# A change to a kernel

A Trainium2 kernel in raw Bass. Each change is traced through the code before it is run; then its result is given, and at the end why.

## The inputs

From the reference program:

~~~python
kernel_name = 'mk_adj_preln_d2_adj_r2_4a18cd'
_drawn_inputs = setup_inputs
def setup_inputs(seed: int=0):
    np.random.seed(seed)
    _w = jnp.asarray
    def _rec_inputs():
        import jax
        import jax.numpy as jnp
        _gk = jax.random.key(seed)
        x = -0.0005207 + 1.001 * jax.random.normal(jax.random.fold_in(_gk, 1), (2048, 256), jnp.float32)
        _w = (1.0 + jnp.arange(2048, dtype=jnp.float32)) ** (-0.5)
        _w = _w / _w.mean()
        _pij = jnp.clip(0.0078125 * _w[:, None] * _w[None, :], 0.0, 1.0)
        _a = jax.random.uniform(jax.random.fold_in(_gk, 2), (2048, 2048)) < _pij
        _af = _a.astype(jnp.float32)
        adj = _af
        return (x, adj)
    x, adj = _rec_inputs()
    def _L0_gnn_setup():
        import jax, jax.numpy as jnp
        import numpy as np
        N = 2048
        INPUT_DIM = 256
        KEY_DIM = 64
        OUT_DIM = 256
        N_HEADS = 8
        IDENTITY_BIAS = 0.01
        MASK_VAL = 1e+16
        def _xavier(key, shape, gain=np.sqrt(2.0)):
            std = gain * np.sqrt(2.0 / (shape[-2] + shape[-1]))
            return jax.random.normal(key, shape, dtype=jnp.float32) * np.float32(std)
        key = jax.random.key(seed)
        kx, ka, kk, kq, kv, ko = jax.random.split(key, 6)
        node_matrix = jax.random.normal(kx, (N, INPUT_DIM), dtype=jnp.float32)
        adjacency_matrix = jax.random.bernoulli(ka, 0.01, (N, N)).astype(jnp.float32)
        Wks = _xavier(kk, (N_HEADS, INPUT_DIM, KEY_DIM))
        Wqs = _xavier(kq, (N_HEADS, INPUT_DIM, KEY_DIM))
        Wvs = _xavier(kv, (N_HEADS, INPUT_DIM, KEY_DIM))
        Wo = _xavier(ko, (N_HEADS, KEY_DIM, OUT_DIM))
        return {'node_matrix': node_matrix, 'adjacency_matrix': adjacency_matrix, 'Wks': Wks, 'Wqs': Wqs, 'Wvs': Wvs, 'Wo': Wo}
    _L0_gnn_all = _L0_gnn_setup()
    _L0_gnn_in = {k: v for k, v in _L0_gnn_all.items() if k in ('Wks', 'Wqs', 'Wvs', 'Wo')}
    del _L0_gnn_all
    def _L1_gnn_setup():
        import jax, jax.numpy as jnp
        import numpy as np
        EPS = 1e-08
        key = jax.random.key(seed)
        k1, k2, k3, k4 = jax.random.split(key, 4)
        N, IN, OUT = (4096, 256, 256)
        x = jax.random.normal(k1, (N, IN), dtype=jnp.float32)
        adj = jax.random.uniform(k2, (N, N), dtype=jnp.float32)
        W = jax.random.normal(k3, (OUT, IN), dtype=jnp.float32) * (1.0 / np.sqrt(IN))
        b = jax.random.normal(k4, (OUT,), dtype=jnp.float32) * 0.01
        return {'x': x, 'adj': adj, 'W': W, 'b': b}
    _L1_gnn_all = _L1_gnn_setup()
    _L1_gnn_in = {k: v for k, v in _L1_gnn_all.items() if k in ('W', 'b')}
    del _L1_gnn_all
    return {'x': x, 'adj': adj, 'L0_gnn_Wks': _L0_gnn_in['Wks'], 'L0_gnn_Wqs': _L0_gnn_in['Wqs'], 'L0_gnn_Wvs': _L0_gnn_in['Wvs'], 'L0_gnn_Wo': _L0_gnn_in['Wo'], 'L1_gnn_W': _L1_gnn_in['W'], 'L1_gnn_b': _L1_gnn_in['b']}
def setup_inputs(seed=0):
    import zlib
    import numpy as np
    out = dict(_drawn_inputs(seed))
    spreads = {}
    factors = {'L1_gnn_b': 8.0}
    for name, (base, spread) in spreads.items():
        noise = np.random.default_rng([zlib.crc32(name.encode()), seed]).standard_normal(out[name].shape)
        drawn = base * np.exp(spread * noise) if base else spread * noise
        out[name] = jnp.asarray(drawn.astype(out[name].dtype))
    for name, factor in factors.items():
        out[name] = (out[name] * factor).astype(out[name].dtype)
    return out
~~~

## The kernel

This version passes the check below. Parts that the changes do not touch are left out, as marked.

~~~python
import concourse.bass as bass
from concourse import mybir
from contextlib import ExitStack
LAG = 3
LAG_BUFS = 4
LEAD = 3
PIECES = (1.3, 1.3, 0.65, 0.65)
AHEAD = (1.3, 7.8, 14.3, 20.8)
SPACING = 0.99
def place_jobs(jobs, steps):
    places, at = [], 0.0
    for _ in range(steps):
# ... lines 13 to 17 left out
    for n, job in enumerate(jobs):
# ... lines 19 to 34 left out
def adj_preln_kernel(nc, x, adj, Wks, Wqs, Wvs, Wo, W1, b1, out):
    fp32 = mybir.dt.float32
    fp16 = mybir.dt.float16
# ... lines 38 to 40 left out
    N, D = x.shape
    H, _, KD = Wqs.shape
    P = 128
    NT = N // P
    KT = D // P
    HK = H * KD
    CT = HK // P
    QB = 512
    NB = N // QB
    TB = QB // P
    MP = NT // 2
    ST = NB * MP
    HALF = 1024
    LN_EPS, DEG_EPS = 1e-5, 1e-8
    BIG = float(2 ** 53)
    MASK_STEP, DIAG_EPS = mask_constants()
    WS = 64.0
    VW = 2 * KD + 1
    JOBS = aux_jobs(NB, TB, N // HALF)
    NJ = len(JOBS) + 1
    POS = {job: i for i, job in enumerate(JOBS)}
    CROW_LAST = ("crow", NB // 2 - 1)
    PERIOD = JOBS[:LEAD] + [CROW_LAST] + JOBS[LEAD:]
    def job(h, kind, i):
        if (kind, i) == CROW_LAST:
            return (h + 1) * NJ + (LEAD - 1 if not (isinstance(h, int) and h == H - 1) else -1)
        n = POS[(kind, i)]
        if isinstance(h, int) and h == 0:
# ... lines 69 to 74 stand in the diff
        lo, hi = jobs[0], jobs[-1] + 1
        if JOBS[lo - 1][0] == "crow" and lo > 0:
            lo -= 1
        if JOBS[hi - 1:hi] and t == NT:
            hi = len(JOBS)
        mine = JOBS[lo:hi]
# ... lines 81 to 84 left out
    def lo_count(h, s):
        mine = sum(pool_step(k) for k in range(s + 1))
        total = sum(pool_step(k) for k in range(ST))
        return h * (ST - total) + (s + 1 - mine), h * total + mine
# ... lines 89 to 91 left out
    mask_dram = nc.dram_tensor("mask_rows", (NT, P, N), bf16, kind="Internal").ap()
    ctx = ExitStack()
    with ctx:
# ... lines 95 to 98 left out
        def sem(name):
            return ctx.enter_context(nc.semaphore(name))
        mask_T = sb("mask_T", [P, NT, N], bf16)
        mask_row = sb("mask_row", [P, 2, N], bf16)
        packs = sb("packs", [P, 2, 4, N], fp16)
        split_hi = sb("split_hi", [P, HALF], fp16)
        split_lo = sb("split_lo", [P, HALF], fp16)
        values = sb("values", [P, 2, NT, VW], fp16)
# ... lines 107 to 109 left out
        work = sb("work", [P, 6 * 1024], fp32)
        heads_out = sb("heads_out", [P, NT, HK], fp32)
        junk = sb("junk", [P, HALF], bf16)
        id32 = sb("id32", [P, P], fp32)
        id16 = sb("id16", [P, P], fp16)
        idb = sb("idb", [P, P], bf16)
# ... lines 116 to 122 left out
        stats = sb("stats", [P, NT, 6], fp32)
        mv = sb("mv", [P, NT, 2], fp32)
        ve = sb("ve", [P, NT], fp32)
        root = sb("root", [P, NT], fp32)
        rstd = sb("rstd", [P, NT], fp32)
        newton = sb("newton", [P, NT], fp32)
        shift = sb("shift", [P, NT], fp32)
        deg = sb("deg", [P, NT], fp32)
        deg_root = sb("deg_root", [P, NT], fp32)
        dis = sb("dis", [P, NT], fp32)
        adj_diag = sb("adj_diag", [P, NT], fp32)
# ... lines 134 to 144 left out
        heads_flat = heads_out[:, :, :].rearrange("p t c -> p (t c)")
        rows_in = heads_flat[:, 0:NA * N].rearrange("p (b m) -> p b m", b=NA)
        wv_in = heads_flat[:, NA * N:NA * N + KT * HK].rearrange("p (t c) -> p t c", t=KT)
        NM = 6
        mask_packs = packs[:, 1, :, :].bitcast(bf16)
        def mask_buf(t):
            return mask_packs[:, t % NM, :] if t % NM < 4 else mask_row[:, t % NM - 4, :]
# ... lines 152 to 155 left out
        wo = late[:, 0:CT * D].rearrange("p (c d) -> p c d", d=D)
        w1_in = late[:, CT * D:(CT + KT) * D].rearrange("p (t d) -> p t d", d=D)
        bias = late[:, (CT + KT) * D:(CT + KT + 1) * D]
        w1T = wv[:, :, :, :].rearrange("p a t c -> p (a t c)").bitcast(fp32)[:, 0:KT * D]\
            .rearrange("p (t d) -> p t d", d=D)
        x2 = packs[:, 0, :, :].rearrange("p a n -> p (a n)").bitcast(fp32)\
# ... lines 162 to 178 stand in the diff
        x_parts = [sem(f"x_parts{i}") for i in range(4)]
        rows_loaded = [sem(f"rows_loaded{i}") for i in range(NA)]
        mask_loaded = [sem(f"mask_loaded{i}") for i in range(2)]
        mask_stored = [sem(f"mask_stored{i}") for i in range(NM)]
        x_again = sem("x_again")
        out_stored = sem("out_stored")
# ... lines 185 to 191 stand in the diff
        norm_done = sem("norm_done")
        tr_done = sem("tr_done")
        tr_hi = sem("tr_hi")
        tr_used = sem("tr_used")
# ... lines 196 to 204 left out
        aux_done = sem("aux_done")
# ... lines 206 to 209 left out
        scores_ready = sem("scores_ready")
        exp_done = sem("exp_done")
        hi_done = sem("hi_done")
        lo_dve = sem("lo_dve")
# ... lines 214 to 222 stand in the diff
        g_hi = sem("g_hi")
        g_ready = sem("g_ready")
        adjT_ready = sem("adjT_ready")
        x2b_ready = sem("x2b_ready")
        agg_done = sem("agg_done")
        agg_ready = sem("agg_ready")
        y_done = sem("y_done")
        y_ready = sem("y_ready")
# ... lines 231 to 233 left out
        def _(sp):
            for i in range(4):
                part = slice(i * NT // 4, (i + 1) * NT // 4)
                sp.dma_start(x_in[:, part, :], x_rows[:, part, :]).then_inc(x_parts[i], 16)
# ... lines 238 to 256 left out
            sp.wait_ge(aux_done, 2 * job(0, "max", 2 * NT - 1) + 2)
            def mask_rows(h):
                for t in range(NT):
                    if t >= 2:
                        sp.wait_ge(aux_done, 2 * job(h, "max", 2 * t - 3) + 2)
                    elif not (isinstance(h, int) and h == 1):
                        sp.wait_ge(aux_done, 2 * job(h - 1, "max", 2 * (NT + t) - 3) + 2)
                    sp.dma_start(mask_row[:, t % 2, :], mask_dram[t]).then_inc(mask_loaded[t % 2], 16)
# ... lines 265 to 268 left out
            sp.wait_ge(scores_ready, (H - 1) * ST)
            sp.dma_start(x2, x_rows).then_inc(x_again, 16)
            sp.wait_ge(aux_done, 2 * job(H - 1, "max", 0) + 2)
            sp.dma_start(wo, Wo.rearrange("h k d -> (h k) d").rearrange("(c p) d -> p c d", p=P))\
                .then_inc(late_loaded, 16)
            sp.dma_start(w1_in, W1.rearrange("(t p) d -> p t d", p=P)).then_inc(late_loaded, 16)
            sp.dma_start(bias, b1.rearrange("(a d) -> a d", a=1).to_broadcast([P, D])).then_inc(late_loaded, 16)
            for t in range(NT):
                sp.wait_ge(y_ready, t + 1)
                sp.dma_start(out_rows[:, t, :], x2[:, t, :]).then_inc(out_stored, 16)
            sp.wait_ge(out_stored, 16 * NT)
        @block.gpsimd
        def _(pool):
            g = nc.gpsimd
            g.memset(id32[:, :], 0.0).then_inc(order_pool, 1)
            g.memset(diag_floor[:, :], -BIG).then_inc(order_pool, 1)
            pool.wait_ge(order_pool, 2)
            g.affine_select(out=id32[:, :], in_=id32[:, :], compare_op=ALU.not_equal, fill=1.0,
                            base=0, pattern=[[-1, P]], channel_multiplier=1).then_inc(consts, 1)
            g.affine_select(out=diag_floor[:, :], in_=diag_floor[:, :], compare_op=ALU.not_equal,
                            fill=DIAG_EPS, base=0, pattern=[[-1, P]], channel_multiplier=1).then_inc(consts, 1)
            pool.wait_ge(consts, 2)
# ... lines 291 to 298 stand in the diff
            masks_stored(pool)
            pool.wait_ge(maskT_filled, NT)
            pool.wait_ge(aux_done, 2 * job(0, "max", 2 * NT - 1) + 2)
            g.memset(packs[64:65, 1, 1, :], -1.0).then_inc(order_pool, 1)
            pool.wait_ge(order_pool, 3)
            low_parts(0)
# ... lines 305 to 311 stand in the diff
                rows = x2[:, b * TB:(b + 1) * TB, :]
                g.tensor_tensor(rows, rows, bias.rearrange("p (o d) -> p o d", o=1).to_broadcast([P, TB, D]),
                                ALU.add).then_inc(x2b_ready, 1)
        @block.scalar
        def _(act):
            a = nc.scalar
            for half in range(2):
                cols = slice(half * NT // 2, (half + 1) * NT // 2)
                act.wait_ge(var_ready, half + 1)
                a.activation(root[:, cols], ve[:, cols], ACT.Sqrt).then_inc(root_ready, 1)
            def raw_mask(t):
                act.wait_ge(rows_loaded[t % NA], 16 * (t // NA + 1))
                if t >= NM:
                    act.wait_ge(mask_stored[t % NM], 16 * (t // NM))
                    act.wait_ge(maskT_filled, t - NM + 1)
                    act.wait_ge(aux_done, 2 * job(0, "max", 2 * (t - NM) + 1) + 2)
                a.activation(mask_buf(t)[:, :], rows_in[:, t % NA, :], ACT.Copy, scale=BIG, bias=-BIG,
                             accum_out=deg[:, t:t + 1]).then_inc(mask_raw, 1)
            def keep_mask_T(t):
                act.wait_ge(maskT_filled, t + 1)
                a.activation(mask_T[:, 0:MP, t * P:(t + 1) * P],
                             sc_bf(t)[:, 0:HALF].rearrange("p (m q) -> p m q", q=P), ACT.Copy).then_inc(maskT_act, 1)
            for t in range(NT):
                if t % 8 == 0:
                    act.wait_ge(rstd_ready, t // 8 + 1)
                last = a.activation(h_in[:, t, :], x_in[:, t, :], ACT.Relu,
                                    bias=shift[:, t:t + 1], scale=rstd[:, t:t + 1])
                if t % 8 == 7:
                    last.then_inc(norm_done, 1)
            for g in range(2 * KT):
                half, t = g // KT, g % KT
                act.wait_ge(tr_done, g + 1)
                a.activation(hT[:, 0, t, half * HALF:(half + 1) * HALF], group_ps(g), ACT.Copy).then_inc(tr_hi, 1)
# ... lines 345 to 351 left out
            def probabilities(h, first):
                for s in range(ST):
                    n = h * ST + s
                    act.wait_ge(scores_ready, n + 1)
                    if not first or s >= 2:
                        ps = s - 2 if s >= 2 else s - 2 + ST
# ... lines 358 to 362 left out
                    a.activation(prob(s), sc_flat(s), ACT.Exp).then_inc(exp_done, 1)
                    if not first or s >= LAG_BUFS:
                        act.wait_ge(pv_done, n - LAG_BUFS + 1)
                    act.wait_ge(exp_done, n + 1)
                    a.activation(prob_hi(s), prob(s), ACT.Copy).then_inc(hi_done, 1)
            probabilities(0, True)
            with act.Fori(0, (H - 2) // 2) as i:
# ... lines 370 to 409 stand in the diff
            chain = {"base": 0, "n": 0}
            def link(ins):
                chain["n"] += 1
                return ins.then_inc(order_dve, 1)
            def settle():
                dve.wait_ge(order_dve, chain["base"] + chain["n"])
            def newton_rsqrt(y, r, value, w):
                link(v.reciprocal(y, r))
                settle()
                link(v.tensor_tensor(w, y, y, ALU.mult))
                settle()
                link(v.tensor_tensor(w, w, value, ALU.mult))
                settle()
                link(v.tensor_scalar(w, w, -0.5, 1.5, ALU.mult, ALU.add))
                settle()
                link(v.tensor_tensor(y, y, w, ALU.mult))
                settle()
# ... lines 427 to 429 left out
            for half in range(2):
                cols = slice(half * NT // 2, (half + 1) * NT // 2)
# ... lines 432 to 439 left out
                v.tensor_scalar(ve[:, cols], mv[:, cols, 1], LN_EPS, None, ALU.add).then_inc(var_ready, 1)
                dve.wait_ge(root_ready, half + 1)
                newton_rsqrt(rstd[:, cols], root[:, cols], ve[:, cols], newton[:, cols])
                v.scalar_tensor_tensor(out=shift[:, cols], in0=mv[:, cols, 0], scalar=-1.0, in1=rstd[:, cols],
                                       op0=ALU.mult, op1=ALU.mult).then_inc(rstd_ready, 1)
            dve.wait_ge(w_loaded, 16 * 3 * KT)
            for src, dst, q in ((wqk_in[:, :, :, 0:KD], wqk[:, :, :, :, 0:KD], True),
                                (wqk_in[:, :, :, KD:2 * KD], wqk[:, :, :, :, KD:2 * KD], False),
                                (wv_in, wv[:, :, :, :], False)):
                scale = WS * KD ** -0.5 if q else WS
# ... lines 450 to 455 left out
            dve.sem_inc(w_split, 1)
            for g in range(2 * KT):
                half, t = g // KT, g % KT
                cols = slice(half * HALF, (half + 1) * HALF)
                dve.wait_ge(tr_hi, g + 1)
                v.tensor_tensor(hT[:, 1, t, cols], group_ps(g), hT[:, 0, t, cols], ALU.subtract).then_inc(tr_used, 1)
            def drain(h, kind, i, par, in_loop, masks_here=False):
# ... lines 463 to 494 left out
                elif kind == "max":
# ... lines 496 to 499 left out
                    for c in range(2):
                        quarter = 2 * half + c
                        dve.wait_ge(aux_ready, 2 * n + 1 + c)
                        if in_loop:
                            dve.sem_inc(max_begun, 1)
                        v.tensor_tensor_reduce(out=junk[:, c * QB:(c + 1) * QB], in0=aux_ps[:, c, :],
                                               in1=rows[:, quarter * QB:(quarter + 1) * QB],
                                               scale=1.0, scalar=-3e38, op0=ALU.add, op1=ALU.max,
                                               accum_out=cmax[:, par, t, quarter:quarter + 1]).then_inc(aux_done, 1)
                    if i % (4 * TB) == 4 * TB - 1:
                        tiles = slice(i // (4 * TB) * 2 * TB, (i // (4 * TB) + 1) * 2 * TB)
                        dve.wait_ge(aux_done, 2 * n + 2)
                        v.tensor_reduce(out=c16[:, par, tiles], in_=cmax[:, par, tiles, :],
                                        axis=mybir.AxisListType.X, op=ALU.max).then_inc(c_ready, 1)
                else:
                    dve.wait_ge(aux_ready, 2 * n + 2)
                    v.tensor_copy(qB(par)[64:65, i * HALF:(i + 1) * HALF], aux_flat[0:1, :]).then_inc(aux_done, 2)
            dve.wait_ge(consts, NC)
            def finish_mask(t):
                blk = mask_buf(t)[:, t * P:(t + 1) * P]
# ... lines 520 to 526 left out
                v.tensor_tensor(blk, blk, diag_floor[:, :], ALU.max).then_inc(mask_built, 1)
# ... lines 528 to 547 left out
            def evacuate(h, b):
                settle()
                link(v.reciprocal(o_rec[:, :], acc[:, :, 2 * KD]))
                link(v.tensor_copy(o_lo[:, :, :], acc[:, :, 0:KD]))
                settle()
                v.tensor_tensor(o_sum[:, :, :], acc[:, :, KD:2 * KD], o_lo[:, :, :], ALU.add).then_inc(acc_used, 1)
                dve.wait_ge(acc_used, NB * h + b + 1)
# ... lines 555 to 560 stand in the diff
                if not first:
                    chain["base"], chain["n"] = LINKS * h + (links0 - 3), 0
                def low(hh, st):
                    if not pool_step(st):
                        dve.wait_ge(hi_done, hh * ST + st + 1)
                        v.tensor_tensor(prob_lo(st), prob(st), prob_hi(st), ALU.subtract).then_inc(lo_dve, 1)
                def drains(slot):
                    for kind, i in at_slot[slot]:
                        if (kind, i) == CROW_LAST:
                            drain(h, kind, i, par, True)
                        elif not last:
# ... lines 572 to 587 stand in the diff
                    want = LINKS - (3 if first else 0)
                    assert chain["n"] - (links0 if first else 0) == want, (chain["n"], want)
            period(0, 0, True, False)
            with dve.Fori(0, (H - 2) // 2) as i:
# ... lines 592 to 655 stand in the diff
            m = nc.tensor
            pe.wait_ge(consts, NC)
            for g in range(2 * KT):
# ... lines 659 to 661 left out
                for u in range(8):
                    last = m.transpose(group_ps(g)[:, u * P:(u + 1) * P], h_in[:, half * 8 + u, t * P:(t + 1) * P],
                                       id32[:, :])
                last.then_inc(tr_done, 1)
            pe.wait_ge(w_split, 1)
            pe.wait_ge(tr_used, 2 * KT)
            TERMS = ((0, 0), (1, 0), (0, 1))
            def fill(h, kind, i, par, in_loop):
                n = job(h, kind, i)
                if kind == "max" and i == 0:
                    pe.wait_ge(packs_ready, 2 * h + 2)
                if kind == "crow":
                    pe.wait_ge(c_ready, NB // 2 * h + i + 1)
                def bank(c):
                    if in_loop or n >= 1:
                        pe.wait_ge(aux_done, 2 * n - 1 + c)
                if kind == "proj":
                    for c in range(2):
                        bank(c)
                        if in_loop:
                            pe.sem_inc(proj_begun, 1)
                        cols = slice(i * HALF + c * QB, i * HALF + (c + 1) * QB)
                        steps = [(t, wp, hp) for t in range(KT) for wp, hp in TERMS]
                        for k, (t, wp, hp) in enumerate(steps):
                            weights = wqk[:, wp, t, :, :].rearrange("p h c -> p (h c)")
                            last = m.matmul(aux_ps[:, c, :], weights[:, bass.ds(h * 2 * KD, 2 * KD)],
                                            hT[:, hp, t, cols], start=(k == 0), stop=(k == len(steps) - 1))
                        last.then_inc(aux_ready, 1)
                elif kind == "value":
                    bank(1)
                    for u in range(NT):
                        steps = [(t, wp, hp) for t in range(KT) for wp, hp in TERMS]
                        for k, (t, wp, hp) in enumerate(steps):
                            last = m.matmul(aux_flat[:, u * KD:(u + 1) * KD], hT[:, hp, t, u * P:(u + 1) * P],
                                            wv[:, wp, t, bass.ds(h * KD, KD)],
                                            start=(k == 0), stop=(k == len(steps) - 1))
                    last.then_inc(aux_ready, 2)
# ... lines 699 to 705 left out
                else:
                    bank(1)
                    for u in range(2 * TB):
                        t = i * 2 * TB + u
                        last = m.matmul(aux_flat[0:1, u * P:(u + 1) * P], c16[:, par, t:t + 1],
                                        id16[:, :], start=True, stop=True)
                    last.then_inc(aux_ready, 2)
            def transpose_mask(t):
# ... lines 714 to 717 left out
                for u in range(NT):
                    last = m.transpose(sc_bf(t)[:, u * P:(u + 1) * P], mask_buf(t)[:, u * P:(u + 1) * P],
                                       idb[:, :])
                last.then_inc(maskT_filled, 1)
# ... lines 722 to 734 left out
            def scores(h, s, par, first, a):
                b, pair = s // MP, s % MP
                if s % (2 * MP) == 0 and a == 0:
                    pe.wait_ge(aux_done, 2 * job(h, "crow", b // 2) + 2)
                if a == 0 and (not first or s >= 2):
                    pe.wait_ge(exp_done, h * ST + s - 1)
# ... lines 741 to 746 left out
                last = m.matmul(dst, mask_id[:, :], mask_T[:, t, q], start=False, stop=True)
                if a == 1:
                    last.then_inc(scores_ready, 1)
            def weigh(h, s, par, first, a):
                b, pair = s // MP, s % MP
# ... lines 752 to 756 left out
                if pair == 0 and a == 0 and not (first and b == 0):
                    pe.wait_ge(acc_used, NB * h + b)
                t = 2 * pair + a
                for u in range(TB):
                    cols = slice(a * QB + u * P, a * QB + (u + 1) * P)
                    m.matmul(acc[:, u, 0:VW], prob_hi(s)[:, cols], values[:, par, t, :],
                             start=(t == 0 and u % 2 == 0), stop=False, skip_group_check=True)
                    last = m.matmul(acc[:, u, KD:VW], prob_lo(s)[:, cols], values[:, par, t, KD:VW],
# ... lines 765 to 770 stand in the diff
                        if (kind, i) == CROW_LAST:
                            fill(h, kind, i, par, True)
                        elif not last:
                            fill(h + 1, kind, i, 1 - par, True)
                for s in range(ST):
# ... lines 776 to 781 stand in the diff
                        elif not first:
                            weigh(h - 1, ST + s - LAG, 1 - par, False, a)
                        fills(4 * s + 2 + a)
            period(0, 0, True, False)
            with pe.Fori(0, (H - 2) // 2) as i:
# ... lines 787 to 795 stand in the diff
                for u in range(KT):
                    last = m.transpose(scores_ps[0][:, 1, t * D + u * P:t * D + (u + 1) * P],
# ... lines 798 to 848 stand in the diff
    for i in range(1024):
        step = 1 + i / 1024
        want = 0.01 / step
# ... lines 852 to 856 left out
        if best is None or miss < best[0]:
# ... lines 858 to 880 left out
~~~

## The check

Each version is built for the chip and then run in the instruction-level simulator with its race detector on. The run must end, and the outputs must be finite and agree with the reference within bounds. A version can fail by a data race, a semaphore race, a deadlock, NaN or inf, wrong values, a read of memory that it has not written, or a refusal by the build. The simulator fills memory that was never written with NaN and refuses most reads of bytes that still belong to an earlier tile.

## Change 1, to the kernel above

~~~diff
--- before.py
+++ after.py
@@ -69,6 +69,15 @@
             return n
         return h * NJ + n - (n < LEAD)
     at_slot = place_jobs(PERIOD, ST)
+    def out_step(t):
+        return MP + LAG + 1 + 2 * t
+    IN_LOOP = (ST - MP - LAG - 1) // 2
+    def out_tile(s):
+        t = (s - out_step(0)) // 2
+        return t if s >= out_step(0) and s % 2 == out_step(0) % 2 and t < NT else None
+    RESTORE = {8: [(0, 0), (0, 1)], 10: [(0, 2), (0, 3)], 20: [(1, 0)], 22: [(1, 1)], 24: [(1, 2)],
+               26: [(1, 3)], 28: [(2, 0)], 30: [(2, 1)]}
+    RESTORE_LATE = [(2, 2), (2, 3)] + [(3, k) for k in range(NT // TB)]
     def head0_jobs(t):
         first = 0 if t == 3 else 2 * (t - 1)
         jobs = [n for n, (kind, i) in enumerate(JOBS) if kind == "max" and first <= i < 2 * t]
@@ -162,17 +171,27 @@
             .rearrange("p (t d) -> p t d", d=D)
         g_split = hT[:, :, :, :].rearrange("p a b n -> p (a b n)")\
             .rearrange("p (t a d) -> p t a d", a=2, d=D)
-        def ot_sb(t): return work[:, 2048 + 512 * (t % 2):2560 + 512 * (t % 2)]
+        wo_parts = mask_row[:, 0, :].bitcast(fp16).rearrange("p (a c d) -> p a c d", a=2, d=D)
+        even_values = values[:, 0, :, :].rearrange("p t c -> p (t c)")
+        def o_parts(t): return even_values[:, 2 * HK * (t % 2):2 * HK * (t % 2 + 1)]
+        def ot_sb(t): return (split_hi if t % 2 == 0 else split_lo)[:, :]
         def g_f(g): return work[:, 1024 * (g % 2):1024 * (g % 2) + 1024]
-        def agg_sb(b): return work[:, 1024 * (b % 2):1024 * (b % 2) + 1024]
+        def agg_sb(b): return work[:, 1024 * b + 2048:1024 * b + 3072]
         scores_ps = [pb(f"scores_ps{i}", [P, 2, QB], fp32) for i in range(2)]
         aux_ps = pb("aux_ps", [P, 2, QB], fp32)
         acc_ps = pb("acc_ps", [P, 2, QB], fp32)
         acc = acc_ps[:, :, :].rearrange("p b (j c) -> p (b j) c", c=QB // 2)
         aux_flat = aux_ps[:, :, :].rearrange("p b c -> p (b c)")
+        acc_flat = acc_ps[:, :, :].rearrange("p b c -> p (b c)")
+        ot_ps = aux_ps[:, 0, :].bitcast(fp16)
+        wo_ps = aux_ps[:, 1, 0:D]
         def sc_flat(i): return scores_ps[i % 2][:, :, :].rearrange("p b c -> p (b c)")
         def group_ps(g):
-            return (sc_flat(0), sc_flat(1), aux_flat, acc_ps[:, :, :].rearrange("p b c -> p (b c)"))[g]
+            return (sc_flat(0), sc_flat(1), aux_flat, acc_flat)[g]
+        def agg_ps(b):
+            return (scores_ps[0], scores_ps[1], aux_ps, acc_ps)[b][:, :, :]
+        def y_ps(t):
+            return scores_ps[t // 2 % 2][:, t % 2, 0:D]
         def sc_bf(i): return sc_flat(i).bitcast(bf16)
         w_loaded = sem("w_loaded")
         late_loaded = sem("late_loaded")
@@ -185,7 +204,6 @@
         consts = sem("consts")
         order_dve = sem("order_dve")
         order_pool = sem("order_pool")
-        order_act = sem("order_act")
         var_ready = sem("var_ready")
         root_ready = sem("root_ready")
         rstd_ready = sem("rstd_ready")
@@ -214,9 +232,13 @@
         lo_pool = sem("lo_pool")
         pv_done = sem("pv_done")
         acc_used = sem("acc_used")
-        heads_done = sem("heads_done")
+        wo_split = sem("wo_split")
+        o_hi_ready = sem("o_hi_ready")
+        o_lo_pool = sem("o_lo_pool")
+        o_lo_dve = sem("o_lo_dve")
         ot_filled = sem("ot_filled")
-        ot_ready = sem("ot_ready")
+        ot_dve = sem("ot_dve")
+        ot_act = sem("ot_act")
         wo_done = sem("wo_done")
         x2_done = sem("x2_done")
         g_norm = sem("g_norm")
@@ -291,8 +313,13 @@
             g.tensor_copy(id16[:, :], id32[:, :]).then_inc(consts, 1)
             g.tensor_copy(idb[:, :], id32[:, :]).then_inc(consts, 1)
             g.tensor_scalar(mask_id[:, :], id32[:, :], MASK_STEP, None, ALU.mult).then_inc(consts, 1)
-            def low_parts(h):
+            def low_parts(h, last=False):
                 for s in range(ST):
+                    t = out_tile(s + 1)
+                    if last and t is not None:
+                        pool.wait_ge(o_hi_ready, t + 1)
+                        g.tensor_tensor(o_parts(t)[:, HK:2 * HK], heads_out[:, t, :], o_parts(t)[:, 0:HK],
+                                        ALU.subtract).then_inc(o_lo_pool, 1)
                     if pool_step(s):
                         pool.wait_ge(hi_done, h * ST + s + 1)
                         g.tensor_tensor(prob_lo(s), prob(s), prob_hi(s), ALU.subtract).then_inc(lo_pool, 1)
@@ -305,7 +332,7 @@
             with pool.Fori(0, (H - 2) // 2) as i:
                 low_parts(2 * i + 1)
                 low_parts(2 * i + 2)
-            low_parts(H - 1)
+            low_parts(H - 1, True)
             pool.wait_ge(late_loaded, 48)
             for b in range(NB):
                 pool.wait_ge(g_norm, b + 1)
@@ -370,40 +397,47 @@
                 probabilities(2 * i + 1, False)
                 probabilities(2 * i + 2, False)
             probabilities(H - 1, False)
+            def keep_heads_T(t):
+                act.wait_ge(ot_filled, t + 1)
+                act.wait_ge(wo_done, t - 1)
+                a.activation(ot_sb(t), ot_ps, ACT.Copy).then_inc(ot_act, 1)
+            def block_roots(n, first, end):
+                cols = slice(first * TB, end * TB)
+                act.wait_ge(var_ready, 4 + n)
+                a.activation(root[:, cols], ve[:, cols], ACT.Sqrt).then_inc(root_ready, 1)
+            def normalise(n, b):
+                act.wait_ge(rstd_ready, 3 + n)
+                if b >= 2:
+                    act.wait_ge(g_ready, b - 1)
+                for u in range(TB):
+                    k = b * TB + u
+                    last = a.activation(g_f(b)[:, u * D:(u + 1) * D], x2[:, k, :], ACT.Relu,
+                                        bias=shift[:, k:k + 1], scale=rstd[:, k:k + 1])
+                last.then_inc(g_norm, 1)
+                act.wait_ge(g_norm, b + 1)
+                a.activation(g_split[:, b * TB:(b + 1) * TB, 0, :],
+                             g_f(b).rearrange("p (t d) -> p t d", d=D), ACT.Copy).then_inc(g_hi, 1)
             act.wait_ge(var_ready, 3)
-            a.activation(deg_root[:, :], dis[:, :], ACT.Sqrt).then_inc(root_ready, 1)
-            act.wait_ge(pv_done, H * ST)
+            a.activation(deg_root[:, :], deg[:, :], ACT.Sqrt).then_inc(root_ready, 1)
+            block_roots(0, 0, 2)
+            keep_heads_T(IN_LOOP)
+            keep_heads_T(IN_LOOP + 1)
             act.wait_ge(w1_tr, 1)
             a.activation(w1T.rearrange("p a b -> p (a b)"), scores_ps[0][:, 1, :], ACT.Copy).then_inc(w1_used, 1)
-            for t in range(NT):
-                act.wait_ge(ot_filled, t + 1)
-                if t >= 2:
-                    act.wait_ge(wo_done, t - 1)
-                a.activation(ot_sb(t), scores_ps[t % 2][:, 0, :], ACT.Copy).then_inc(ot_ready, 1)
-                if t % TB == TB - 1:
-                    b = t // TB
-                    act.wait_ge(var_ready, 4 + b)
-                    a.activation(root[:, b * TB:t + 1], ve[:, b * TB:t + 1], ACT.Sqrt).then_inc(root_ready, 1)
-                if t % TB == 2 and t > TB or t == NT - 1:
-                    for b in ([t // TB - 1] if t < NT - 1 else [NB - 1]):
-                        act.wait_ge(rstd_ready, 3 + b)
-                        if b >= 2:
-                            act.wait_ge(g_ready, b - 1)
-                        for u in range(TB):
-                            k = b * TB + u
-                            last = a.activation(g_f(b)[:, u * D:(u + 1) * D], x2[:, k, :], ACT.Relu,
-                                                bias=shift[:, k:k + 1], scale=rstd[:, k:k + 1])
-                        last.then_inc(g_norm, 1)
-                        act.wait_ge(g_norm, b + 1)
-                        a.activation(g_split[:, b * TB:(b + 1) * TB, 0, :],
-                                     g_f(b).rearrange("p (t d) -> p t d", d=D), ACT.Copy).then_inc(g_hi, 1)
+            act.wait_ge(pv_done, H * ST)
+            normalise(0, 0)
+            keep_heads_T(NT - 4)
+            normalise(0, 1)
+            block_roots(1, 2, 3)
+            keep_heads_T(NT - 3)
+            keep_heads_T(NT - 2)
+            normalise(1, 2)
+            keep_heads_T(NT - 1)
+            block_roots(2, 3, 4)
+            normalise(2, 3)
             for b in range(NB):
                 act.wait_ge(agg_done, b + 1)
-                if b < 2:
-                    act.wait_ge(g_ready, NB)
-                else:
-                    act.wait_ge(y_done, TB * (b - 1))
-                a.activation(agg_sb(b), sc_flat(b), ACT.Copy).then_inc(agg_ready, 1)
+                a.activation(agg_sb(b), agg_ps(b).rearrange("p b c -> p (b c)"), ACT.Copy).then_inc(agg_ready, 1)
         @block.vector
         def _(dve):
             v = nc.vector
@@ -555,6 +589,73 @@
                 link(v.tensor_tensor(heads_out[:, b * TB:(b + 1) * TB, bass.ds(h * KD, KD)], o_sum[:, :, :],
                                      o_rec[:, :].rearrange("p (t o) -> p t o", o=1).to_broadcast([P, TB, KD]),
                                      ALU.mult))
+            def split_heads(t, both):
+                settle()
+                if t >= 2:
+                    dve.wait_ge(ot_filled, t - 1)
+                v.tensor_copy(o_parts(t)[:, 0:HK], heads_out[:, t, :]).then_inc(o_hi_ready, 1)
+                if both:
+                    dve.wait_ge(o_hi_ready, t + 1)
+                    v.tensor_tensor(o_parts(t)[:, HK:2 * HK], heads_out[:, t, :], o_parts(t)[:, 0:HK],
+                                    ALU.subtract).then_inc(o_lo_dve, 1)
+            def keep_heads_T(t):
+                dve.wait_ge(ot_filled, t + 1)
+                if t >= 2:
+                    dve.wait_ge(wo_done, t - 1)
+                v.tensor_copy(ot_sb(t), ot_ps).then_inc(ot_dve, 1)
+            def residual(t):
+                dve.wait_ge(wo_done, t + 1)
+                v.scalar_tensor_tensor(out=x2[:, t, :], in0=wo_ps, scalar=1.0 / WS, in1=x2[:, t, :],
+                                       op0=ALU.mult, op1=ALU.add).then_inc(x2_done, 1)
+                dve.wait_ge(x2_done, t + 1)
+                link(v.bn_stats(stats[:, t, :], x2[:, t, :]))
+                settle()
+                link(v.bn_aggr(mv[:, t, :], stats[:, t, :]))
+            def variances(first, end):
+                cols = slice(first * TB, end * TB)
+                settle()
+                v.tensor_scalar(ve[:, cols], mv[:, cols, 1], LN_EPS, None, ALU.add).then_inc(var_ready, 1)
+            def scales(n, first, end):
+                cols = slice(first * TB, end * TB)
+                dve.wait_ge(root_ready, 4 + n)
+                newton_rsqrt(rstd[:, cols], root[:, cols], ve[:, cols], newton[:, cols])
+                link(v.scalar_tensor_tensor(out=rstd[:, cols], in0=rstd[:, cols], scalar=0.25, in1=dis[:, cols],
+                                            op0=ALU.mult, op1=ALU.mult))
+                settle()
+                v.scalar_tensor_tensor(out=shift[:, cols], in0=mv[:, cols, 0], scalar=-1.0, in1=rstd[:, cols],
+                                       op0=ALU.mult, op1=ALU.mult).then_inc(rstd_ready, 1)
+            def low_g(b):
+                dve.wait_ge(g_hi, b + 1)
+                v.tensor_tensor(g_split[:, b * TB:(b + 1) * TB, 1, :], g_f(b).rearrange("p (t d) -> p t d", d=D),
+                                g_split[:, b * TB:(b + 1) * TB, 0, :], ALU.subtract).then_inc(g_ready, 1)
+            def restore(b, k):
+                if k == 0:
+                    dve.wait_ge(scores_ready, (H - 1) * ST + (b + 1) * MP)
+                part = mask_T[:, k * TB:(k + 1) * TB, b * QB:(b + 1) * QB]
+                link(v.tensor_scalar(part, part, 1.0 / BIG, 1.0, ALU.mult, ALU.add))
+                if k == NT // TB - 1:
+                    settle()
+                    for t in range(b * TB, (b + 1) * TB):
+                        blk = mask_T[:, t, t * P:(t + 1) * P]
+                        v.scalar_tensor_tensor(out=blk, in0=idb[:, :], scalar=adj_diag[:, t:t + 1], in1=blk,
+                                               op0=ALU.mult, op1=ALU.add).then_inc(adjT_ready, 1)
+            def last_head(s):
+                if s == 6:
+                    link(v.tensor_scalar(adj_diag[:, :], adj_diag[:, :], 1.0 / BIG, None, ALU.mult))
+                    link(v.tensor_scalar(deg[:, :], deg[:, :], 1.0 / BIG, float(N), ALU.mult, ALU.add))
+                    settle()
+                    v.tensor_scalar(deg[:, :], deg[:, :], DEG_EPS, None, ALU.add).then_inc(var_ready, 1)
+                if s == 7:
+                    dve.wait_ge(late_loaded, 48)
+                    dve.wait_ge(aux_done, 2 * job(H - 1, "max", 2 * NT - 1) + 2)
+                    hi, lo = (wo_parts[:, a, :, :].rearrange("p c d -> p (c d)") for a in range(2))
+                    flat = wo.rearrange("p c d -> p (c d)")
+                    link(v.tensor_scalar(hi, flat, WS, None, ALU.mult))
+                    settle()
+                    v.scalar_tensor_tensor(out=lo, in0=flat, scalar=WS, in1=hi, op0=ALU.mult,
+                                           op1=ALU.subtract).then_inc(wo_split, 1)
+                for b, k in RESTORE.get(s, ()):
+                    restore(b, k)
             LINKS = 3 * NB + 5
             links0 = chain["n"]
             def period(h, par, first, last):
@@ -572,16 +673,28 @@
                             drain(h + 1, kind, i, 1 - par, True)
                 for s in range(ST):
                     drains(4 * s)
+                    if last:
+                        last_head(s)
                     if s >= 1:
                         low(h, s - 1)
+                    if last and out_tile(s + 1) is not None:
+                        split_heads(out_tile(s + 1), False)
                     drains(4 * s + 1)
                     drains(4 * s + 2)
+                    if last and out_tile(s) is not None:
+                        keep_heads_T(out_tile(s))
                     if (s - LAG) % MP == MP - 1 and s >= LAG:
                         dve.wait_ge(pv_done, h * ST + s - LAG + 1)
                         evacuate(h, (s - LAG) // MP)
                     if s == LAG - 1 and not first:
                         dve.wait_ge(pv_done, h * ST)
                         evacuate(h - 1, NB - 1)
+                    if last and out_tile(s - 1) is not None:
+                        if s == out_step(0) + 1:
+                            dve.wait_ge(x_again, 16)
+                        residual(out_tile(s - 1))
+                        if out_tile(s - 1) == 2 * TB - 1:
+                            variances(0, 2)
                     drains(4 * s + 3)
                 low(h, ST - 1)
                 if not last:
@@ -592,64 +705,38 @@
                 period(2 * i + 1, 1, False, False)
                 period(2 * i + 2, 0, False, False)
             period(H - 1, 1, False, True)
+            split_heads(IN_LOOP + 1, True)
+            dve.wait_ge(root_ready, 3)
+            newton_rsqrt(dis[:, :], deg_root[:, :], deg[:, :], newton[:, :])
+            scales(0, 0, 2)
+            residual(IN_LOOP)
             dve.wait_ge(pv_done, H * ST)
             evacuate(H - 1, NB - 1)
-            settle()
-            dve.sem_inc(heads_done, 1)
-            link(v.tensor_scalar(adj_diag[:, :], adj_diag[:, :], 1.0 / BIG, None, ALU.mult))
-            link(v.tensor_scalar(deg[:, :], deg[:, :], 1.0 / BIG, float(N), ALU.mult, ALU.add))
-            settle()
-            link(v.tensor_scalar(dis[:, :], deg[:, :], DEG_EPS, None, ALU.add))
-            settle()
-            dve.sem_inc(var_ready, 1)
-            for t in range(NT):
-                link(v.tensor_scalar(mask_T[:, t, :], mask_T[:, t, :], 1.0 / BIG, 1.0, ALU.mult, ALU.add))
-            settle()
-            for t in range(NT):
-                blk = mask_T[:, t, t * P:(t + 1) * P]
-                v.scalar_tensor_tensor(out=blk, in0=idb[:, :], scalar=adj_diag[:, t:t + 1], in1=blk,
-                                       op0=ALU.mult, op1=ALU.add).then_inc(adjT_ready, 1)
-            dve.wait_ge(root_ready, 3)
-            link(v.tensor_copy(ve[:, :], dis[:, :]))
-            settle()
-            newton_rsqrt(dis[:, :], deg_root[:, :], ve[:, :], newton[:, :])
-            dve.wait_ge(x_again, 16)
-            for t in range(NT):
-                dve.wait_ge(wo_done, t + 1)
-                link(v.tensor_tensor(x2[:, t, :], x2[:, t, :], aux_ps[:, t % 2, 0:D], ALU.add))
-                settle()
-                dve.sem_inc(x2_done, 1)
-                link(v.bn_stats(stats[:, t, :], x2[:, t, :]))
-                settle()
-                link(v.bn_aggr(mv[:, t, :], stats[:, t, :]))
-                if t % TB == TB - 1:
-                    b = t // TB
-                    cols = slice(b * TB, t + 1)
-                    settle()
-                    link(v.tensor_scalar(ve[:, cols], mv[:, cols, 1], LN_EPS, None, ALU.add))
-                    settle()
-                    dve.sem_inc(var_ready, 1)
-                    dve.wait_ge(root_ready, 4 + b)
-                    newton_rsqrt(rstd[:, cols], root[:, cols], ve[:, cols], newton[:, cols])
-                    link(v.scalar_tensor_tensor(out=rstd[:, cols], in0=rstd[:, cols], scalar=0.25, in1=dis[:, cols],
-                                                op0=ALU.mult, op1=ALU.mult))
-                    settle()
-                    link(v.scalar_tensor_tensor(out=shift[:, cols], in0=mv[:, cols, 0], scalar=-1.0,
-                                                in1=rstd[:, cols], op0=ALU.mult, op1=ALU.mult))
-                    settle()
-                    dve.sem_inc(rstd_ready, 1)
-                if t % TB == TB - 1 and t >= 2 * TB - 1 or t == NT - 1:
-                    for b in ([t // TB - 1] + ([NB - 1] if t == NT - 1 else [])):
-                        dve.wait_ge(g_hi, b + 1)
-                        v.tensor_tensor(g_split[:, b * TB:(b + 1) * TB, 1, :],
-                                        g_f(b).rearrange("p (t d) -> p t d", d=D),
-                                        g_split[:, b * TB:(b + 1) * TB, 0, :], ALU.subtract).then_inc(g_ready, 1)
+            split_heads(NT - 4, True)
+            split_heads(NT - 3, True)
+            residual(IN_LOOP + 1)
+            variances(2, 3)
+            low_g(0)
+            split_heads(NT - 2, True)
+            scales(1, 2, 3)
+            low_g(1)
+            residual(NT - 4)
+            split_heads(NT - 1, True)
+            residual(NT - 3)
+            residual(NT - 2)
+            low_g(2)
+            residual(NT - 1)
+            variances(3, 4)
+            scales(2, 3, 4)
+            low_g(3)
+            for b, k in RESTORE_LATE:
+                restore(b, k)
             link(v.tensor_scalar(dis[:, :], dis[:, :], 4.0, None, ALU.mult))
             settle()
             dve.wait_ge(x2b_ready, NB)
             for t in range(NT):
                 dve.wait_ge(y_done, t + 1)
-                v.scalar_tensor_tensor(out=x2[:, t, :], in0=acc_ps[:, t % 2, 0:D], scalar=dis[:, t:t + 1],
+                v.scalar_tensor_tensor(out=x2[:, t, :], in0=y_ps(t), scalar=dis[:, t:t + 1],
                                        in1=x2[:, t, :], op0=ALU.mult, op1=ALU.add).then_inc(y_ready, 1)
         @block.tensor
         def _(pe):
@@ -765,6 +852,34 @@
                                     start=False, stop=(t == NT - 1), skip_group_check=True)
                 if a == 1:
                     last.then_inc(pv_done, 1)
+            def heads_T_kept(t):
+                if t < IN_LOOP:
+                    pe.wait_ge(ot_dve, t + 1)
+                else:
+                    pe.wait_ge(ot_act, t - IN_LOOP + 1)
+            def transpose_heads(t):
+                if t <= IN_LOOP:
+                    pe.wait_ge(o_lo_pool, t + 1)
+                else:
+                    pe.wait_ge(o_lo_dve, t - IN_LOOP)
+                if t == 0:
+                    pe.wait_ge(aux_done, 2 * job(H - 1, *CROW_LAST) + 2)
+                else:
+                    heads_T_kept(t - 1)
+                for u in range(2 * CT):
+                    last = m.transpose(ot_ps[:, u * P:(u + 1) * P], o_parts(t)[:, u * P:(u + 1) * P], id16[:, :])
+                last.then_inc(ot_filled, 1)
+            def project_out(t):
+                heads_T_kept(t)
+                if t == 0:
+                    pe.wait_ge(wo_split, 1)
+                else:
+                    pe.wait_ge(x2_done, t)
+                steps = [(c, wp, op) for c in range(CT) for wp, op in TERMS]
+                for k, (c, wp, op) in enumerate(steps):
+                    last = m.matmul(wo_ps, ot_sb(t)[:, op * HK + c * P:op * HK + (c + 1) * P],
+                                    wo_parts[:, wp, c, :], start=(k == 0), stop=(k == len(steps) - 1))
+                last.then_inc(wo_done, 1)
             def period(h, par, first, last):
                 def fills(slot):
                     for kind, i in at_slot[slot]:
@@ -776,6 +891,10 @@
                     for a in range(2):
                         scores(h, s, par, first, a)
                         fills(4 * s + a)
+                        if last and a == 0 and out_tile(s) is not None:
+                            transpose_heads(out_tile(s))
+                        if last and a == 1 and out_tile(s - 1) is not None:
+                            project_out(out_tile(s - 1))
                     for a in range(2):
                         if s >= LAG:
                             weigh(h, s - LAG, par, first, a)
@@ -787,9 +906,13 @@
                 period(2 * i + 1, 1, False, False)
                 period(2 * i + 2, 0, False, False)
             period(H - 1, 1, False, True)
-            for s in range(ST - LAG, ST):
+            for n, s in enumerate(range(ST - LAG, ST)):
+                if n < 2:
+                    transpose_heads(IN_LOOP + n)
                 for a in range(2):
                     weigh(H - 1, s, 1, False, a)
+                if n < 2:
+                    project_out(IN_LOOP + n)
             pe.wait_ge(late_loaded, 48)
             pe.wait_ge(exp_done, H * ST)
             for t in range(KT):
@@ -798,51 +921,45 @@
                                        w1_in[:, u, t * P:(t + 1) * P], id32[:, :])
             last.then_inc(w1_tr, 1)
             pe.wait_ge(w1_used, 1)
-            pe.wait_ge(heads_done, 1)
-            for t in range(NT + 1):
-                if t < NT:
-                    if t >= 2:
-                        pe.wait_ge(ot_ready, t - 1)
-                    for c in range(CT):
-                        last = m.transpose(scores_ps[t % 2][:, 0, c * P:(c + 1) * P],
-                                           heads_out[:, t, c * P:(c + 1) * P], id32[:, :])
-                    last.then_inc(ot_filled, 1)
-                if t >= 1:
-                    k = t - 1
-                    pe.wait_ge(ot_ready, k + 1)
-                    if k >= 2:
-                        pe.wait_ge(x2_done, k - 1)
-                    for c in range(CT):
-                        last = m.matmul(aux_ps[:, k % 2, 0:D], ot_sb(k)[:, c * P:(c + 1) * P], wo[:, c, :],
-                                        start=(c == 0), stop=(c == CT - 1))
-                    last.then_inc(wo_done, 1)
-            pe.wait_ge(adjT_ready, NT)
-            pe.wait_ge(g_ready, NB)
-            def aggregate(b):
-                if b >= 2:
-                    pe.wait_ge(agg_ready, b - 1)
+            def aggregate(b, t):
                 for c in range(KT):
-                    for t in range(NT):
-                        for part in range(2):
-                            last = m.matmul(scores_ps[b % 2][:, c, :], g_split[:, t, part, c * P:(c + 1) * P],
-                                            mask_T[:, t, b * QB:(b + 1) * QB],
-                                            start=(t == 0 and part == 0), stop=(t == NT - 1 and part == 1))
-                last.then_inc(agg_done, 1)
+                    for part in range(2):
+                        last = m.matmul(agg_ps(b)[:, c, :], g_split[:, t, part, c * P:(c + 1) * P],
+                                        mask_T[:, t, b * QB:(b + 1) * QB],
+                                        start=(t == 0 and part == 0), stop=(t == NT - 1 and part == 1))
+                if t == NT - 1:
+                    last.then_inc(agg_done, 1)
+            def first_blocks(t):
+                if t % TB == 0:
+                    pe.wait_ge(g_ready, t // TB + 1)
+                for b in range(2):
+                    aggregate(b, t)
             def transform(b):
-                pe.wait_ge(agg_ready, b + 1)
+                pe.wait_ge(agg_ready, max(b + 1, 2))
                 for u in range(TB):
-                    t = b * TB + u
-                    if t >= 2:
-                        pe.wait_ge(y_ready, t - 1)
+                    if b * TB + u >= 4:
+                        pe.wait_ge(y_ready, b * TB + u - 3)
                     for c in range(KT):
-                        last = m.matmul(acc_ps[:, t % 2, 0:D],
+                        last = m.matmul(y_ps(b * TB + u),
                                         agg_sb(b)[:, c * QB + u * P:c * QB + (u + 1) * P],
                                         w1T[:, c, :], start=(c == 0), stop=(c == KT - 1))
                     last.then_inc(y_done, 1)
-            aggregate(0)
-            for b in range(1, NB):
-                aggregate(b)
-                transform(b - 1)
+            pe.wait_ge(adjT_ready, 2 * TB)
+            for n in range(4):
+                transpose_heads(NT - 4 + n)
+                first_blocks(2 * n)
+                first_blocks(2 * n + 1)
+                project_out(NT - 4 + n)
+            for t in range(8, NT):
+                first_blocks(t)
+            for b in range(2, NB):
+                pe.wait_ge(adjT_ready, (b + 1) * TB)
+                if b == 2:
+                    pe.wait_ge(x2_done, NT)
+                for t in range(NT):
+                    aggregate(b, t)
+                transform(b - 2)
+            transform(NB - 2)
             transform(NB - 1)
 def mask_constants():
     best = None
~~~

### Trace

1. Inventory, in diff order.
- `out_step`, `IN_LOOP`, `out_tile`, `RESTORE`: a step schedule.
- Aliases: `wo_parts` on `mask_row[:, 0]`, `o_parts` on `values[:, 0]`, `ot_sb` on `split_hi`/`split_lo`, `agg_sb` on `work[2048:6144]`, `ot_ps` and `wo_ps` on the two aux banks, `agg_ps` and `y_ps` on scores, aux and acc banks.
- Semaphores: `order_act`, `heads_done`, `ot_ready` go; `wo_split`, `o_hi_ready`, `o_lo_pool`, `o_lo_dve`, `ot_dve`, `ot_act` come.
- Pool: low halves of head tiles. ACT: new tail. DVE: helpers, `last_head`, hooks in `period`, new tail. PE: `transpose_heads`, `project_out`, interleaved tail.

2. Numbers. NT=16, ST=32, MP=8, NB=TB=4, CT=4, HK=512, D=256. `out_step(t)` = 12+2t and `IN_LOOP` = 10. `out_tile(12)`=0, `out_tile(30)`=9, and `out_tile(32)`=10 because 10 < NT. At s=31 Pool and DVE both evaluate `out_tile(s + 1)`=10, so tile 10 is split inside the loop. PE's `if t <= IN_LOOP: pe.wait_ge(o_lo_pool, t + 1)` wants 11, and Pool gives 11 for tiles 0..10. Tiles 11..15 give `o_lo_dve` 1..5, and PE wants t-10.

3. Shapes. `even_values` has 16*129=2064 fp16; the two `o_parts` use 2048. `wo_parts` needs 2*4*256=2048, the row's size. `ot_ps` is 2048 bytes, one bank, holding eight 128-column transposes. `split_hi` has 1024 fp16. `agg_sb(3)` ends at 6144, the end of `work`. The fp16 transposes write fp16, and PSUM reads of any dtype are legal for DVE and ACT. SBUF does not grow.

4. Are head tiles final when split? Block b of head 7 is evacuated where (s-3)%8==7: s=10, 18, 26. Tiles 0, 4 and 8 are split at s=11, 19 and 27. Tiles 12..15 follow `evacuate(H - 1, NB - 1)`. `split_heads` opens with `settle()`, and Pool's read follows `o_hi_ready`.

5. May `values[:, 0]` be overwritten? Head 6's last weighing runs in period 7 at s<3. DVE does `dve.wait_ge(pv_done, h * ST)` at s=2, before s=11. Head 7 reads par 1. Reuse of an `o_parts` slot waits `ot_filled` t-1, which covers tile t-2; that transpose itself waited for the Pool or DVE low half, so Pool's reads are covered too.

6. `mask_row[:, 0]` is overwritten at s=7 after `aux_done` for max job 31 of head 7, the last reader of mask rows; each loaded row was consumed by those jobs. `dve.wait_ge(late_loaded, 48)` counts three full DMAs. `hi` is settled before `lo`, and `lo` carries `wo_split`. Some SP lines there are left out.

7. Aux banks. Tile 0's transpose waits `aux_done` for `job(7, crow, 1)` = 8*NJ-1, the final aux job. Could that fill come after s=12 on PE, a self-wait? `place_jobs` is mostly left out, but the job is fourth in `PERIOD` and was already required before scores at s=16. Its early list position suggests a slot well before 48; the printed lines do not prove it. Later, bank 0 is protected by `heads_T_kept(t - 1)`, bank 1 by `x2_done` t. The engines use opposite banks otherwise.

8. Loop cycle check at s=20, tile 4. PE waits `o_lo_pool` 5; Pool, at its s=19, waits `o_hi_ready` 5; DVE at s=19 waits `ot_filled` 3, from PE step 16. DVE's `low(18)` needs only scores 18. DVE then waits `ot_filled` 5 at s=20. PE step 21 waits `ot_dve` 5 and `x2_done` 4, the latter from DVE step 19. DVE step 21 waits `wo_done` 5. At s=18 `evacuate` waits for weigh 15, which PE issues after transpose 3. No cycle.

9. Is the mask restored too early? `restore(b, 0)` waits `scores_ready` at 224+8(b+1), so every score of query block b is finished; parts touch only that block's columns. At s=8 this needs scores 7, which needs exp 5 and lo 3, both before DVE's wait. The diagonal correction follows `settle()`. `adjT_ready` reaches 8, 12, 16, as PE asks.

10. Link bases: would extra links in period 7 break the loop assertion? `want` sits under `if not last:`. The base for h=7 is reset at its start, and later settles use the growing `n`.

11. Counts. `var_ready`: 2, then 3 (degree), 4, 5, 6; ACT waits 3, 4, 5, 6. `root_ready`: 3, then 4, 5, 6. `rstd_ready`: 3, 4, 5 against `3 + n`. `variances(0, 2)` runs at s=27 after tile 7.

12. Tail cycle check. ACT: degree root, roots 0, keeps 10 and 11, W1. PE's project 11 needs `x2_done` 11 from `residual(10)`, behind `scales(0,0,2)`, whose root ACT issued before keep 10. Project 12 needs `ot_act` 3 (after `normalise(0,0)`) and `x2_done` 12. `first_blocks(0)` needs `low_g(0)`, which is behind residual 11, already projected. Then `scales(1)` needs root 5, issued by ACT after keep 12 and `normalise(0,1)`; keep 12 needs transpose 12, already issued. Split 15 waits `ot_filled` 14, issued before `first_blocks(2)`. `low_g(2)` needs `normalise(1,2)`, before keep 15. Residual 15 waits `wo_done` 16. All progress.

13. `g_f` lies in `work[0:2048]`. Where prob buffers sit is partly left out, but ACT waits `pv_done` H*ST before `normalise(0, 0)`. `g_f` reuse waits `g_ready` b-1. `agg_sb` no longer overlaps `g_f` and has its own slot for each block, so the removed `g_ready`/`y_done` waits have no buffer left to guard.

14. Aggregation banks. `agg_ps(0)` and `(1)` start after `exp_done` H*ST and `w1_used`. Each bank holds one group, and transposes clear bits only in aux bank 0. `agg_ps(2)` and `(3)` start after `x2_done` 16, which follows the last evacuation and all aux reads. `transform` waits for at least two `agg_ready`, so `y_ps` overwrites copied sums; t>=4 waits `y_ready` t-3, covering its bank four tiles back.

15. Values. `wo_parts` is Wo*64 in two parts, TERMS drops only lo*lo, and `residual` multiplies by 1/WS. Degree plus eps is the old quantity, and `dis` is multiplied by 4 only after all `scales`. Head outputs and 64*Wo (about 7) fit fp16.

16. Same-engine reads: `x2_done` is awaited before `bn_stats`, `bn_stats` is settled before `bn_aggr`. The Trainium skill's VectorE page warns that its DRAIN does not protect such reads; these waits do.

17. Weighing. No fault was reached. The riskiest new access is the reuse of aux banks during head 7, closed by `pe.wait_ge(aux_done, 2 * job(H - 1, *CROW_LAST) + 2)` and then `heads_T_kept`. The residual risk is unseen placement and aliases. The forecast is a pass.

Verdict before the run: it passes the check (chance of passing: 84 in 100).

### Result

The version passed the check.

## Why change 1 passed

A near version failed with a semaphore race:

~~~text
SemaphoreRace: DVE (I-4355) increments semaphore 152:o_lo_ready from 11 to 12 and is not ordered after PE (I-10055)'s wait for it >= 11, which can be met by Pool (I-730) (incremented it to 11) and also by this update: on hardware the wait may pass after either.
~~~

From that version to this one (the hunks that bear on the fault; 4 others are left out):

~~~diff
--- before.py
+++ after.py
@@ -235,7 +235,9 @@
         wo_split = sem("wo_split")
         o_hi_ready = sem("o_hi_ready")
-        o_lo_ready = sem("o_lo_ready")
+        o_lo_pool = sem("o_lo_pool")
+        o_lo_dve = sem("o_lo_dve")
         ot_filled = sem("ot_filled")
-        ot_ready = sem("ot_ready")
+        ot_dve = sem("ot_dve")
+        ot_act = sem("ot_act")
         wo_done = sem("wo_done")
         x2_done = sem("x2_done")
@@ -318,5 +320,5 @@
                         pool.wait_ge(o_hi_ready, t + 1)
                         g.tensor_tensor(o_parts(t)[:, HK:2 * HK], heads_out[:, t, :], o_parts(t)[:, 0:HK],
-                                        ALU.subtract).then_inc(o_lo_ready, 1)
+                                        ALU.subtract).then_inc(o_lo_pool, 1)
                     if pool_step(s):
                         pool.wait_ge(hi_done, h * ST + s + 1)
@@ -596,13 +598,13 @@
                     dve.wait_ge(o_hi_ready, t + 1)
                     v.tensor_tensor(o_parts(t)[:, HK:2 * HK], heads_out[:, t, :], o_parts(t)[:, 0:HK],
-                                    ALU.subtract).then_inc(o_lo_ready, 1)
+                                    ALU.subtract).then_inc(o_lo_dve, 1)
             def keep_heads_T(t):
                 dve.wait_ge(ot_filled, t + 1)
                 if t >= 2:
                     dve.wait_ge(wo_done, t - 1)
-                v.tensor_copy(ot_sb(t), ot_ps).then_inc(ot_ready, 1)
+                v.tensor_copy(ot_sb(t), ot_ps).then_inc(ot_dve, 1)
             def residual(t):
                 dve.wait_ge(wo_done, t + 1)
-                v.scalar_tensor_tensor(out=x2[:, t, :], in0=wo_ps(t), scalar=1.0 / WS, in1=x2[:, t, :],
+                v.scalar_tensor_tensor(out=x2[:, t, :], in0=wo_ps, scalar=1.0 / WS, in1=x2[:, t, :],
                                        op0=ALU.mult, op1=ALU.add).then_inc(x2_done, 1)
                 dve.wait_ge(x2_done, t + 1)
@@ -851,22 +853,30 @@
                 if a == 1:
                     last.then_inc(pv_done, 1)
+            def heads_T_kept(t):
+                if t < IN_LOOP:
+                    pe.wait_ge(ot_dve, t + 1)
+                else:
+                    pe.wait_ge(ot_act, t - IN_LOOP + 1)
             def transpose_heads(t):
-                pe.wait_ge(o_lo_ready, t + 1)
+                if t <= IN_LOOP:
+                    pe.wait_ge(o_lo_pool, t + 1)
+                else:
+                    pe.wait_ge(o_lo_dve, t - IN_LOOP)
                 if t == 0:
                     pe.wait_ge(aux_done, 2 * job(H - 1, *CROW_LAST) + 2)
                 else:
-                    pe.wait_ge(ot_ready, t)
+                    heads_T_kept(t - 1)
                 for u in range(2 * CT):
                     last = m.transpose(ot_ps[:, u * P:(u + 1) * P], o_parts(t)[:, u * P:(u + 1) * P], id16[:, :])
                 last.then_inc(ot_filled, 1)
             def project_out(t):
-                pe.wait_ge(ot_ready, t + 1)
+                heads_T_kept(t)
                 if t == 0:
                     pe.wait_ge(wo_split, 1)
-                if t >= 2:
-                    pe.wait_ge(x2_done, t - 1)
+                else:
+                    pe.wait_ge(x2_done, t)
                 steps = [(c, wp, op) for c in range(CT) for wp, op in TERMS]
                 for k, (c, wp, op) in enumerate(steps):
-                    last = m.matmul(wo_ps(t), ot_sb(t)[:, op * HK + c * P:op * HK + (c + 1) * P],
+                    last = m.matmul(wo_ps, ot_sb(t)[:, op * HK + c * P:op * HK + (c + 1) * P],
                                     wo_parts[:, wp, c, :], start=(k == 0), stop=(k == len(steps) - 1))
                 last.then_inc(wo_done, 1)
~~~

The place most easily broken is the handover of low halves from Pool to DVE. `low_parts` produces tiles 0 to 10 and `split_heads(..., True)` produces tiles 11 to 15.

In the near version both ended in `.then_inc(o_lo_ready, 1)`, and PE waited for `t + 1`. For tile 10 that is `>= 11`. DVE's split of tile 11 is held by `dve.wait_ge(ot_filled, t - 1)`, which is 10, so only by the transpose of tile 9. It is also held by its own `o_hi_ready`. Neither orders it after Pool's eleventh increment or PE's wait. The message names this: DVE increments 11 to 12, PE waits `>= 11`, and Pool incremented to 11. If DVE came first, PE could read tile 10's low half before Pool wrote it.

The passing version gives each producer its own counter. `o_lo_pool` is awaited as `t + 1` for `t <= IN_LOOP`, and `o_lo_dve` as `t - IN_LOOP` afterwards. The rule, from the message, is that a wait must not be satisfiable by another engine's increment that is ordered neither after the wait nor after the increments the wait counts.

The split of `ot_ready` into `ot_dve` and `ot_act` is the same kind of edit, but the message does not name that counter. In the passing version ACT's first copy, of tile 10, waits `ot_filled` 11, so it comes after PE's waits for the ten DVE copies. The near version also indexed `wo_ps` by tile and waited only for `x2_done` t - 1, so PE could write tile t's product while DVE still read tile t - 1's. Where its `wo_ps(t)` lay is not printed. If both tiles shared a bank, that is a likely bank conflict, but no run shows it.

On a chip. No chip run of this version is shown, and a pass in the simulator leaves that open.

The trace in hindsight. The forecast was right. Step 2 decided it by counting 11 Pool increments and 5 DVE increments on separate semaphores. It never asked what one shared counter would permit, and step 17 ranked aux-bank reuse as the main risk.

Step 8 is false in "`low(18)` needs only scores 18". `hi_done` for step 18 also follows `act.wait_ge(pv_done, n - LAG_BUFS + 1)`, which is 15 within the head. PE issues that weighing of step 14 at its step 17, so no cycle results.

Steps 6, 7 and 13 leaned partly on left-out lines. The pass settles in the simulator the placement of the last `crow` job and the aliases.

To carry over. When production of one stream of tiles passes from one engine to another, check for each wait whether the second engine's increment can arrive before the first engine's increments that the wait counts. If nothing orders it after them or after the wait, matching totals on one semaphore do not identify the tile.
